# Third buffer for the one-hot bit loads, and the hidden-layer norm scaling moved from VectorE to ScalarE

A Trainium2 kernel in raw Bass, reviewed for correctness before it was run.

## The reference

~~~python
import numpy as np
import jax
import jax.numpy as jnp
def _softmax(x, axis=-1):
    return jax.nn.softmax(x, axis=axis)
def _gelu(x):
    return jax.nn.gelu(x, approximate=True)
def _silu(x):
    return jax.nn.silu(x)
def _sigmoid(x):
    return jax.nn.sigmoid(x)
def _layernorm(x, axis=-1, eps=1e-05):
    m = jnp.mean(x, axis=axis, keepdims=True)
    v = jnp.var(x, axis=axis, keepdims=True)
    return (x - m) / jnp.sqrt(v + eps)
def _scatter_add(tgt, idx, src, axis=0):
    return tgt.at[idx].add(src)
def _segment_sum(src, seg, n):
    return jax.ops.segment_sum(src, seg, n)
kernel_name = 'mk_gnn_resnorm_d1_gnn_r32_bbb970'
def setup_inputs(seed: int=0):
    np.random.seed(seed)
    _w = jnp.asarray
    def _rec_inputs():
        import jax
        import jax.numpy as jnp
        _gk = jax.random.key(seed)
        x = -0.000202 + 1 * jax.random.normal(jax.random.fold_in(_gk, 1), (3125, 64), jnp.float32)
        _s = jax.random.randint(jax.random.fold_in(_gk, 2), (50000,), 0, 3125, jnp.int32)
        _d = jax.random.randint(jax.random.fold_in(_gk, 3), (50000,), 0, 3125, jnp.int32)
        _loop = jnp.arange(3125, dtype=jnp.int32)
        src = jnp.concatenate([_s, _d, _loop])
        dst = jnp.concatenate([_d, _s, _loop])
        _o = jnp.argsort(dst, stable=True)
        src = src[_o]
        dst = dst[_o]
        edge_attr_64 = -5.16925e-05 + 1.00005 * jax.random.normal(jax.random.fold_in(_gk, 11), (103125, 64), jnp.float32)
        return (x, src, dst, edge_attr_64)
    x, src, dst, edge_attr_64 = _rec_inputs()
    def _L0_gnn_setup():
        import jax, jax.numpy as jnp
        import numpy as np
        N = 3125
        E = 50000
        C = 64
        H = 64
        L = 4
        EPS_MSG = 1e-07
        LN_EPS = 1e-05
        def _layernorm(x, g, b):
            mu = jnp.mean(x, axis=-1, keepdims=True)
            var = jnp.mean(jnp.square(x - mu), axis=-1, keepdims=True)
            return (x - mu) * jax.lax.rsqrt(var + LN_EPS) * g + b
        def _genconv(h, edge_attr, src, dst, w1, b1, g1, bb1, w2, b2, t):
            msg = jax.nn.relu(h[src] + edge_attr) + EPS_MSG
            m = msg * t
            seg_max = jax.lax.stop_gradient(jax.ops.segment_max(m, dst, num_segments=N))
            ex = jnp.exp(m - seg_max[dst])
            denom = jax.ops.segment_sum(ex, dst, num_segments=N)
            alpha = ex / (denom[dst] + 1e-16)
            agg = jax.ops.segment_sum(msg * alpha, dst, num_segments=N)
            out = h + agg
            z = jax.nn.relu(_layernorm(out @ w1 + b1, g1, bb1))
            return z @ w2 + b2
        key = jax.random.key(seed)
        ks = jax.random.split(key, 16)
        s = 0.05
        return {'x': jax.random.normal(ks[0], (N, C), jnp.float32), 'edge_index': jax.random.randint(ks[1], (2, E), 0, N, jnp.int32), 'edge_attr': jax.random.normal(ks[2], (E, C), jnp.float32), 'enc_node_w': jax.random.normal(ks[3], (C, H), jnp.float32) * s, 'enc_node_b': jnp.zeros((H,), jnp.float32), 'enc_edge_w': jax.random.normal(ks[4], (C, H), jnp.float32) * s, 'enc_edge_b': jnp.zeros((H,), jnp.float32), 'ln_g': jnp.ones((L, H), jnp.float32), 'ln_b': jnp.zeros((L, H), jnp.float32), 'mlp1_w': jax.random.normal(ks[5], (L, H, 2 * H), jnp.float32) * s, 'mlp1_b': jnp.zeros((L, 2 * H), jnp.float32), 'mlp_ln_g': jnp.ones((L, 2 * H), jnp.float32), 'mlp_ln_b': jnp.zeros((L, 2 * H), jnp.float32), 'mlp2_w': jax.random.normal(ks[6], (L, 2 * H, H), jnp.float32) * s, 'mlp2_b': jnp.zeros((L, H), jnp.float32), 't': jnp.ones((L,), jnp.float32)}
    _L0_gnn_all = _L0_gnn_setup()
    _L0_gnn_in = {k: v for k, v in _L0_gnn_all.items() if k in ('enc_node_w', 'enc_node_b', 'enc_edge_w', 'enc_edge_b', 'ln_g', 'ln_b', 'mlp1_w', 'mlp1_b', 'mlp_ln_g', 'mlp_ln_b', 'mlp2_w', 'mlp2_b', 't')}
    del _L0_gnn_all
    return {'x': x, 'src': src, 'dst': dst, 'edge_attr_64': edge_attr_64, 'L0_gnn_enc_node_w': _L0_gnn_in['enc_node_w'], 'L0_gnn_enc_node_b': _L0_gnn_in['enc_node_b'], 'L0_gnn_enc_edge_w': _L0_gnn_in['enc_edge_w'], 'L0_gnn_enc_edge_b': _L0_gnn_in['enc_edge_b'], 'L0_gnn_ln_g': _L0_gnn_in['ln_g'], 'L0_gnn_ln_b': _L0_gnn_in['ln_b'], 'L0_gnn_mlp1_w': _L0_gnn_in['mlp1_w'], 'L0_gnn_mlp1_b': _L0_gnn_in['mlp1_b'], 'L0_gnn_mlp_ln_g': _L0_gnn_in['mlp_ln_g'], 'L0_gnn_mlp_ln_b': _L0_gnn_in['mlp_ln_b'], 'L0_gnn_mlp2_w': _L0_gnn_in['mlp2_w'], 'L0_gnn_mlp2_b': _L0_gnn_in['mlp2_b'], 'L0_gnn_t': _L0_gnn_in['t']}
def reference(x, src, dst, edge_attr_64, L0_gnn_enc_node_w, L0_gnn_enc_node_b, L0_gnn_enc_edge_w, L0_gnn_enc_edge_b, L0_gnn_ln_g, L0_gnn_ln_b, L0_gnn_mlp1_w, L0_gnn_mlp1_b, L0_gnn_mlp_ln_g, L0_gnn_mlp_ln_b, L0_gnn_mlp2_w, L0_gnn_mlp2_b, L0_gnn_t):
    import jax
    import jax.numpy as jnp
    def _L0_gnn_ref(x, edge_index, edge_attr, enc_node_w, enc_node_b, enc_edge_w, enc_edge_b, ln_g, ln_b, mlp1_w, mlp1_b, mlp_ln_g, mlp_ln_b, mlp2_w, mlp2_b, t):
        import jax, jax.numpy as jnp
        import numpy as np
        N = 3125
        E = 50000
        C = 64
        H = 64
        L = 4
        EPS_MSG = 1e-07
        LN_EPS = 1e-05
        def _layernorm(x, g, b):
            mu = jnp.mean(x, axis=-1, keepdims=True)
            var = jnp.mean(jnp.square(x - mu), axis=-1, keepdims=True)
            return (x - mu) * jax.lax.rsqrt(var + LN_EPS) * g + b
        def _genconv(h, edge_attr, src, dst, w1, b1, g1, bb1, w2, b2, t):
            msg = jax.nn.relu(h[src] + edge_attr) + EPS_MSG
            m = msg * t
            seg_max = jax.lax.stop_gradient(jax.ops.segment_max(m, dst, num_segments=N))
            ex = jnp.exp(m - seg_max[dst])
            denom = jax.ops.segment_sum(ex, dst, num_segments=N)
            alpha = ex / (denom[dst] + 1e-16)
            agg = jax.ops.segment_sum(msg * alpha, dst, num_segments=N)
            out = h + agg
            z = jax.nn.relu(_layernorm(out @ w1 + b1, g1, bb1))
            return z @ w2 + b2
        src, dst = (edge_index[0], edge_index[1])
        h = x @ enc_node_w + enc_node_b
        e = edge_attr @ enc_edge_w + enc_edge_b
        h = _genconv(h, e, src, dst, mlp1_w[0], mlp1_b[0], mlp_ln_g[0], mlp_ln_b[0], mlp2_w[0], mlp2_b[0], t[0])
        for i in range(1, L):
            z = jax.nn.relu(_layernorm(h, ln_g[i], ln_b[i]))
            h = h + _genconv(z, e, src, dst, mlp1_w[i], mlp1_b[i], mlp_ln_g[i], mlp_ln_b[i], mlp2_w[i], mlp2_b[i], t[i])
        return jax.nn.relu(_layernorm(h, ln_g[0], ln_b[0]))
    edge_index = jnp.stack([src, dst])
    x = _layernorm(x + _L0_gnn_ref(x, edge_index, edge_attr_64, L0_gnn_enc_node_w, L0_gnn_enc_node_b, L0_gnn_enc_edge_w, L0_gnn_enc_edge_b, L0_gnn_ln_g, L0_gnn_ln_b, L0_gnn_mlp1_w, L0_gnn_mlp1_b, L0_gnn_mlp_ln_g, L0_gnn_mlp_ln_b, L0_gnn_mlp2_w, L0_gnn_mlp2_b, L0_gnn_t), axis=-1)
    return x
_drawn_inputs = setup_inputs
def setup_inputs(seed=0):
    import zlib
    import numpy as np
    out = dict(_drawn_inputs(seed))
    spreads = {'L0_gnn_enc_node_b': (0.0, 0.1),
     'L0_gnn_enc_edge_b': (0.0, 0.1),
     'L0_gnn_ln_g': (1.0, 0.2),
     'L0_gnn_ln_b': (0.0, 0.1),
     'L0_gnn_mlp1_b': (0.0, 0.1),
     'L0_gnn_mlp_ln_g': (1.0, 0.2),
     'L0_gnn_mlp_ln_b': (0.0, 0.1),
     'L0_gnn_mlp2_b': (0.0, 0.1),
     'L0_gnn_t': (1.0, 0.6)}
    factors = {}
    for name, (base, spread) in spreads.items():
        noise = np.random.default_rng([zlib.crc32(name.encode()), seed]).standard_normal(out[name].shape)
        drawn = base * np.exp(spread * noise) if base else spread * noise
        out[name] = jnp.asarray(drawn.astype(out[name].dtype))
    for name, factor in factors.items():
        out[name] = (out[name] * factor).astype(out[name].dtype)
    return out
~~~

## The kernel before

This version passed the check below.

Parts that the change does not touch are left out, as marked.

~~~python
import concourse.bass as bass
from concourse import mybir
from contextlib import ExitStack
P = 128
F = 64
HID = 128
LAYERS = 4
NODES = 3125
EDGES = 103125
NT = -(-NODES // P)
NP_ROWS = NT * P
HALVES = 2
CH = 1024
KT = CH // P
BANK = 512
SLOTS = 3
XS = 4
SQ = 32
NSQ = CH // SQ
FB = F // SQ
NSTORE = P // SQ
EA = -(-EDGES // HALVES)
EB = EDGES - EA
COLS = -(-EA // BANK) * BANK
NBLK = -(-COLS // CH)
TAIL = [512, 512, 256, 128, 128]
WIDTHS = [CH] * ((COLS - sum(TAIL)) // CH) + TAIL
STARTS = [sum(WIDTHS[:_c]) for _c in range(len(WIDTHS))]
NCH = len(WIDTHS)
ROWS = P // HALVES
RC = COLS // ROWS
SKIP = (COLS - EA) // P
BOUNDARY_ROW = NBLK * CH * HALVES
ZERO_ROW = BOUNDARY_ROW + 1
TABLE_ROWS = BOUNDARY_ROW + 2
EPS_MSG = 1e-7
LN_EPS = 1e-5
BIG = 1.5e38
FAR = 1 << 20
GROUPS = [(0, 3), (3, 4), (7, 4), (11, 4), (15, 4), (19, 4), (23, 2)]
NG = len(GROUPS)
TG = 4
H0_GROUPS = [(0, 7), (7, 7), (14, 7), (21, 4)]
KEY_SLOTS = 3
KEEP_CHUNKS = 2
KEEP_SLOTS = 2
NKEEP = -(-NCH // KEEP_CHUNKS)
GB = 5
PIECES_1H = NT // GB
SPLIT = 2
PARTS = [(0, SPLIT), (SPLIT, PIECES_1H)]
HOT_SLOTS = 2
FIRST_CHOSEN = [c for c in range(NCH) if c % 2 == 0 and 4 <= c <= 48]
CHOSEN = [c for c in range(NCH) if (c % 2 == 0 or c % 8 == 5) and 4 <= c <= 48]
BANKS = sorted(set(FIRST_CHOSEN + CHOSEN))
NB1H = len(BANKS)
PART_SCALE = [2.0 ** 14, 2.0 ** 13, 2.0 ** 11, 2.0 ** 7, 2.0 ** -1]
BANK_COLS = HALVES * BANK
SUB = NB1H * BANK_COLS // P
assert ROWS * RC == COLS and sum(n for _, n in GROUPS) == NT and sum(n for _, n in H0_GROUPS) == NT
def width(c):
    return WIDTHS[c]
def tiles(c):
    return width(c) // P
def first_tile(c):
    return SKIP if c == 0 else 0
def chosen(layer):
    return FIRST_CHOSEN if layer == 0 else CHOSEN
# ... lines 69 to 84 left out
GATHERS_UP_TO = []
# ... lines 86 to 90 left out
def gnn_kernel(nc, x_nodes, x_t, dst_stream, src_tiles, src_banks, attr_t, enc_node_w, enc_node_b, enc_edge_w, enc_edge_b,
# ... lines 92 to 95 left out
    ALU, ACT, AX = mybir.AluOpType, mybir.ActivationFunctionType, mybir.AxisListType
# ... lines 97 to 101 left out
    with ExitStack() as ctx:
        def sb(name, shape, dt=f32):
            return ctx.enter_context(nc.sbuf_tensor(name, shape, dt))
        def slots(name, n, shape, dt=f32):
            return [sb(f"{name}{s}", shape, dt) for s in range(n)]
        def sem(name):
            return ctx.enter_context(nc.semaphore(name))
        def sems(name, n):
            return [sem(f"{name}{s}") for s in range(n)]
        ident = sb("ident", [P, P])
# ... lines 112 to 156 left out
        BW = BANK_COLS // 4
        HOT_WORDS = PIECES_1H * GB * BANK_COLS // 4
        N_SHARED, N_AGG, N_BITS = 4 * TG * HID + 4 * TG * F, NT * 2 * F, (PIECES_1H + 1) * BW
        between = sb("between", [P, N_SHARED + N_AGG + N_BITS])
        shared = between[:, 0:N_SHARED]
        agg = between[:, N_SHARED:N_SHARED + N_AGG].rearrange("p (t e) -> p t e", e=2 * F)
        hot = [one_hot, between[:, 0:HOT_WORDS].bitcast(fp8).rearrange("p (i k c) -> p i k c", i=PIECES_1H, k=GB)]
        def carve(at, n, inner):
            return shared[:, at:at + TG * inner * n].rearrange("p (s t e) -> p s t e", s=n, e=inner)
        hid_all, nb_all = carve(0, 2, HID), carve(4 * TG * HID, 2, F)
        hid, nb = [hid_all[:, s] for s in range(2)], [nb_all[:, s] for s in range(2)]
        hidT = [shared[:, (2 + s) * TG * HID:(3 + s) * TG * HID] for s in range(2)]
        z_rest = shared[:, 0:NT * F].rearrange("p (t f) -> p t f", f=F)
        bits_now = [shared[:, 0:N_BITS], between[:, N_SHARED + N_AGG:N_SHARED + N_AGG + N_BITS]]
        bits_words = [b.bitcast(i32) for b in bits_now]
        lane_bytes = [b[:, PIECES_1H * BW:(PIECES_1H + 1) * BW].bitcast(u8) for b in bits_now]
        lane_bits = [shared[:, (PIECES_1H + 1) * BW:(PIECES_1H + 1 + GB) * BW].bitcast(i32),
                     x_sb[:, :, :].rearrange("p t f -> p (t f)")[:, 0:GB * BW].bitcast(i32)]
        lane_miss = shared[:, (PIECES_1H + 1 + GB) * BW:(PIECES_1H + 2 + GB) * BW].bitcast(u8)
        node_in = slots("node_in", 2, [P, TG, F])
        inT = slots("inT", 2, [F + 1, TG * P])
        sq1 = [gath[1][:, s * TG * HID:(s + 1) * TG * HID].rearrange("p (t e) -> p t e", e=HID) for s in range(2)]
        sq2 = slots("sq2", 2, [P, TG, F])
        sq3 = [attr[2][:, s * TG * F:(s + 1) * TG * F].rearrange("p (t f) -> p t f", f=F) for s in range(2)]
        zn = slots("zn", 2, [P, TG, F])
        yn = [attr[s][:, 0:TG * F].rearrange("p (t f) -> p t f", f=F) for s in range(2)]
        var1, sd1, rstd1 = (slots(n, 2, [P, TG]) for n in ("var1", "sd1", "rstd1"))
        var2, sd2, rstd2 = (slots(n, 2, [P, TG]) for n in ("var2", "sd2", "rstd2"))
        var3, sd3, rstd3, mean3 = (slots(n, 2, [P, TG]) for n in ("var3", "sd3", "rstd3", "mean3"))
# ... lines 186 to 218 left out
        X = [ctx.enter_context(nc.psum_tensor(f"X{s}", [P, CH], f32)) for s in range(XS)]
        in_bank = [X[0][:, s * BANK:(s + 1) * BANK] for s in range(2)]
        hid_bank = [X[1][:, s * BANK:(s + 1) * BANK] for s in range(2)]
        turn_bank = [X[2][:, s * BANK:(s + 1) * BANK] for s in range(2)]
        conv_bank = [X[3][:, s * BANK:(s + 1) * BANK] for s in range(2)]
        def ends_at(layer):
            return X[(layer + 1) * NCH % XS][0:1, :]
        h0_bank = [in_bank[0], in_bank[1], hid_bank[0], hid_bank[1]]
        settled = sem("settled")
        x_landed, dst_landed, consts_landed, consts_set = sem("x_landed"), sem("dst_landed"), sem("consts_landed"), sem("consts_set")
        params_landed, t_landed, idx_landed, nodes_landed = sem("params_landed"), sem("t_landed"), sem("idx_landed"), sem("nodes_landed")
        pool_set, ident_set, zero_stored = sem("pool_set"), sem("ident_set"), sem("zero_stored")
        keep_ready, keep_stored, keep_landed = sem("keep_ready"), sem("keep_stored"), sems("keep_landed", KEEP_SLOTS)
        banks_landed, bits_steps, bits_ready, bits_stored = sem("banks_landed"), sem("bits_steps"), sem("bits_ready"), sem("bits_stored")
        bits_landed, off_lane, spread, built = sems("bits_landed", 2), sem("off_lane"), sem("spread"), sem("built")
        used, hot_stored, hot_landed = sem("used"), sems("hot_stored", len(PARTS)), [sems(f"hot_landed{s}_", len(PARTS)) for s in range(HOT_SLOTS)]
        split_steps, z_split, attr_used = sem("split_steps"), sem("z_split"), sem("attr_used")
        keys_stored, prep = sem("keys_stored"), sem("prep")
        diag_ready, bounds_ready, h0_ready, h0_copied = sem("diag_ready"), sem("bounds_ready"), sem("h0_ready"), sem("h0_copied")
        rows_found, keys_gathered = sem("rows_found"), sems("keys_gathered", KEY_SLOTS)
        keys_counted, counted_under, pos_ready = sem("keys_counted"), sem("counted_under"), sem("pos_ready")
        centred, weights_ready = sem("centred"), sem("weights_ready")
        z_ready, z_stored = sem("z_ready"), sem("z_stored")
        attr_landed, gathered, stored = sems("attr_landed", SLOTS), sems("gathered", SLOTS), sems("stored", 2)
        x_ready, msg_ready, tm_ready, pen_ready = sem("x_ready"), sem("msg_ready"), sem("tm_ready"), sem("pen_ready")
        first_max, run_max, last_max, shifted = sem("first_max"), sem("run_max"), sem("last_max"), sem("shifted")
        above_ready, exp_ready, below_ready, decay_ready = sem("above_ready"), sem("exp_ready"), sem("below_ready"), sem("decay_ready")
        weighted, den_ready, num_ready = sem("weighted"), sem("den_ready"), sem("num_ready")
        den_turned, rows_ready = sem("den_turned"), sem("rows_ready")
        ends_t, ends_shifted, ends_exped, ends_step = sem("ends_t"), sem("ends_shifted"), sem("ends_exped"), sem("ends_step")
        ends_ready, ends_stored = sem("ends_ready"), sem("ends_stored")
        agg_gathered = sems("agg_gathered", NG)
        nb_ready = sem("nb_ready")
        node_step, in_ready, in_t, in_copied = sem("node_step"), sem("in_ready"), sem("in_t"), sem("in_copied")
        hidden_ready, var1_ready, sd1_ready = sem("hidden_ready"), sem("var1_ready"), sem("sd1_ready")
        hid_ready, hid_t, hid_copied, conv_ready = sem("hid_ready"), sem("hid_t"), sem("hid_copied"), sem("conv_ready")
        h_added, var2_ready, sd2_ready = sem("h_added"), sem("var2_ready"), sem("sd2_ready")
        y_ready, var3_ready, sd3_ready, rstd3_ready = sem("y_ready"), sem("var3_ready"), sem("sd3_ready"), sem("rstd3_ready")
        fin_ready, out_stored = sem("fin_ready"), sem("out_stored")
        block = ctx.enter_context(nc.Block())
        N_X, N_DST, N_CONST, N_PARAM = 3, 6, 3, 7
        PREP_CHUNKS = range(1, 1 + NT)
        @block.sync
        def _(sp):
# ... lines 263 to 265 left out
            for h in range(HALVES):
                sp.dma_start(dnow[h * ROWS:(h + 1) * ROWS, :], dst_now[h]).then_inc(dst_landed, 16)
                sp.dma_start(dbef[h * ROWS:(h + 1) * ROWS, :], dst_before[h]).then_inc(dst_landed, 16)
                sp.dma_start(last_i[:, h:h + 1], dst_stream[h:h + 1, COLS:COLS + 1].broadcast_to([P, 1])).then_inc(dst_landed, 16)
            sp.dma_start(idx[:, :], src_tiles).then_inc(idx_landed, 16)
            sp.wait_ge(consts_set, 1)
# ... lines 272 to 281 left out
            def load_keep(k):
# ... lines 283 to 288 left out
                for h in range(HALVES):
                    sp.dma_start(keep8[k % KEEP_SLOTS][h * F:(h + 1) * F, 0:n],
                                 keep_stream[h][:, at:at + n].broadcast_to([F, n])).then_inc(keep_landed[k % KEEP_SLOTS], 16)
            def store_rows(layer, c, parts):
                g = layer * NCH + c
                blk, at = block_of(c)
                b0 = at // SQ
                n = NSQ - b0 if layer == 0 and c == NCH - 1 else width(c) // SQ
                sp.wait_ge(rows_ready, g + 1)
                for a in parts:
                    sp.dma_start(rows_by_chunk[blk, a, :, b0:b0 + n, :],
                                 rows[g % 2][a * SQ:(a + 1) * SQ, 0:n].rearrange("i b q j -> i b (q j)")).then_inc(stored[g % 2], 16)
            def load_bits(n):
                if n == 0:
                    sp.wait_ge(bits_stored, 16)
                    sp.wait_ge(z_split, 1)
                if n >= 2:
                    sp.wait_ge(built, (n - 1) * PIECES_1H)
                sp.dma_start(bits_now[n % 2].bitcast(u8).rearrange("p (r c) -> p r c", c=BANK_COLS),
                             bits_dram[:, n * BANK_COLS:(n + 1) * BANK_COLS].unsqueeze(0)
                             .broadcast_to([P, PIECES_1H + 1, BANK_COLS])).then_inc(bits_landed[n % 2], 16)
            def store_part(n, part):
                a, b = PARTS[part]
                sp.wait_ge(built, n * PIECES_1H + b)
                sp.dma_start(one_hot_dram[n * P:(n + 1) * P, a:b], one_hot[:, a:b]).then_inc(hot_stored[part], 16)
            load_attr(0)
            sp.wait_ge(consts_set, 4)
            sp.wait_ge(keep_ready, 1)
            for h in range(HALVES):
                sp.dma_start(keep_stream[h][:, 0:COLS].rearrange("o (r c) -> (o r) c", c=RC),
# ... lines 319 to 323 left out
            load_keep(0)
            sp.dma_start(tcol[:, :], t_in.broadcast_to([P, LAYERS])).then_inc(t_landed, 16)
            sp.wait_ge(keep_ready, 2)
            sp.dma_start(keys_dram, keys).then_inc(keys_stored, 16)
            load_attr(1)
            load_attr(2)
            for k in range(1, KEEP_SLOTS):
                load_keep(k)
            sp.wait_ge(rows_found, 1)
            sp.dma_start(src_i, src_banks).then_inc(banks_landed, 16)
            sp.wait_ge(bits_ready, 1)
            sp.dma_start(bits_dram.rearrange("r (q c) -> q r c", c=SUB), bits).then_inc(bits_stored, 16)
            load_bits(0)
            load_bits(1)
            sp.dma_start(w1[:, :, :], mlp1).then_inc(params_landed, 16)
            sp.dma_start(w2[:, :, :], mlp2_w).then_inc(params_landed, 16)
            sp.dma_start(b2[:, :, :], mlp2_b.broadcast_to([P, LAYERS, F])).then_inc(params_landed, 16)
            sp.dma_start(g1c[:, :], mlp_ln_g).then_inc(params_landed, 16)
            sp.dma_start(b1c[:, :], mlp_ln_b).then_inc(params_landed, 16)
            sp.dma_start(lng[:, :, :], ln_g.broadcast_to([P, LAYERS, F])).then_inc(params_landed, 16)
            sp.dma_start(lnb[:, :, :], ln_b.broadcast_to([P, LAYERS, F])).then_inc(params_landed, 16)
            sp.dma_start(rows_table[ZERO_ROW:ZERO_ROW + 1, :], zero_row[:, :]).then_inc(zero_stored, 16)
            loaded = 3
            for layer in range(LAYERS):
                for c in range(NCH):
                    g = layer * NCH + c
                    if c % KEEP_CHUNKS == 0 and c < NCH - KEEP_CHUNKS and layer * NKEEP + c // KEEP_CHUNKS >= 1:
                        load_keep(layer * NKEEP + c // KEEP_CHUNKS + KEEP_SLOTS - 1)
                    while loaded <= min(g + SLOTS + 2, (layer + 1) * NCH + SLOTS - 1, LAYERS * NCH - 1):
                        load_attr(loaded)
                        loaded += 1
                    if layer == 0:
                        for part in (1, 0):
                            n = bank_of(c + 2 + (part == 0))
                            if n is not None:
                                store_part(n, part)
                        n = bank_of(c + 2)
                        if n is not None and n + 2 < NB1H:
                            load_bits(n + 2)
                    if layer == LAYERS - 1 and c == 0:
                        sp.wait_ge(built, NB1H * PIECES_1H)
                        sp.dma_start(x_sb[:, :, :], x_nodes).then_inc(nodes_landed, 16)
                    store_rows(layer, c, range(NSTORE if c < NCH - 1 else NSTORE // 2))
                sp.wait_ge(ends_ready, layer + 1)
                sp.dma_start(rows_table[BOUNDARY_ROW:BOUNDARY_ROW + 1, :],
                             ends_row[:, :, :, :].rearrange("o f q j -> o (f q j)")).then_inc(ends_stored, 16)
                if layer < LAYERS - 1:
                    load_keep((layer + 1) * NKEEP)
                    for i, (t, n) in enumerate(GROUPS):
                        sp.wait_ge(z_ready, layer * NG + i + 1)
                        sp.dma_start(z_rows[:, t:t + n, :], z_sb[:, t:t + n, :]).then_inc(z_stored, 16)
# ... lines 375 to 437 left out
        def _(pe):
            pe.wait_ge(x_landed, 16 * N_X)
            pe.wait_ge(consts_set, 3)
            for i, (t0, n) in enumerate(H0_GROUPS):
                for t in range(t0, t0 + n):
                    last = nc.tensor.matmul(h0_bank[i][:, (t - t0) * F:(t - t0 + 1) * F], xT[:, t * P:(t + 1) * P],
                                            enc_node[:, :], start=True, stop=True)
                last.then_inc(h0_ready, 1)
            pe.wait_ge(diag_ready, 1)
            nc.tensor.matmul(conv_bank[0][:, 0:P], ones[:, :], diag[:, :], start=True, stop=True).then_inc(bounds_ready, 1)
# ... lines 448 to 450 left out
            def edge_product(layer, c):
# ... lines 452 to 456 left out
                for b in range(0, width(c), BANK):
                    last = nc.tensor.matmul(X[g % XS][:, b:b + BANK], enc_edge2[:, :], attr[s][:, b:b + BANK],
                                            start=True, stop=False)
                last.then_inc(attr_used, 1)
            def add_by_one_hot(layer, c, part):
                x = X[(layer * NCH + c) % XS]
# ... lines 463 to 469 left out
                for i in range(*PARTS[part]):
                    if layer == 0:
                        pe.wait_ge(built, bank_of(c) * PIECES_1H + i + 1)
                    for k in range(GB):
                        for third in range(3):
                            for h in range(HALVES):
                                last = nc.tensor.matmul(x[h * F:(h + 1) * F, BANK:CH], z_parts[:, i * GB + k, third, :],
                                                        bank[:, i, k, h * BANK:(h + 1) * BANK], start=False,
                                                        stop=(i * GB + k == NT - 1 and third == 2))
                    last.then_inc(used, 1)
            def add_rows(layer, c):
                g = layer * NCH + c
                s = g % SLOTS
                pe.wait_ge(gathered[s], 16 * GATHERS_UP_TO[g])
                for k in range(gathered_tiles(layer, c)):
                    last = nc.tensor.matmul(X[g % XS][:, k * P:(k + 1) * P], gath[s][:, k * P:(k + 1) * P], ident[:, :],
                                            is_transpose=True, start=False,
                                            stop=((k + 1) * P % BANK == 0 or k + 1 == tiles(c)))
                last.then_inc(x_ready, 1)
            def turn_z(q, i, n):
                if q >= 2:
# ... lines 491 to 494 left out
            def turn_in(q, n):
                pe.wait_ge(in_ready, q + 1)
                for k in range(n):
                    last = nc.tensor.matmul(in_bank[q % 2][0:F, k * P:(k + 1) * P], node_in[q % 2][:, k, :], ident[:, :],
                                            is_transpose=True, start=False, stop=k == n - 1)
                last.then_inc(in_t, 1)
            def hidden(q, i, n, layer):
                pe.wait_ge(in_copied, q + 1)
                for k in range(n):
                    last = nc.tensor.matmul(hid_bank[q % 2][:, k * HID:(k + 1) * HID], inT[q % 2][:, k * P:(k + 1) * P],
                                            w1[:, layer, :], start=True, stop=True)
                last.then_inc(hidden_ready, 1)
            def turn_hid(q, i, n):
                pe.wait_ge(hid_ready, q + 1)
                for k in range(n):
                    last = nc.tensor.transpose(turn_bank[q % 2][:, k * P:(k + 1) * P], hid[q % 2][:, k, :], ident[:, :])
                last.then_inc(hid_t, 1)
            def convolve(q, i, n, layer):
                pe.wait_ge(hid_copied, q + 1)
                for k in range(n):
                    last = nc.tensor.matmul(conv_bank[q % 2][:, k * F:(k + 1) * F], hidT[q % 2][:, k * P:(k + 1) * P],
                                            w2[:, layer, :], start=True, stop=True)
                last.then_inc(conv_ready, 1)
            for layer in range(LAYERS):
                if layer > 0:
# ... lines 520 to 536 left out
                for n in range(2):
                    last = nc.tensor.matmul(ends_at(layer)[:, (n + 1) * P:(n + 2) * P], state[g % 2][:, n, w - 1:w], ident[:, :],
                                            start=True, stop=True)
                last.then_inc(ends_t, 1)
                pe.wait_ge(ends_ready, layer + 1)
                if layer == 0:
# ... lines 543 to 557 left out
        def _(act):
            def penalties(layer, c):
# ... lines 560 to 566 left out
                nc.scalar.activation(decay[s][:, 0:w], keep8[k % KEEP_SLOTS][:, at:at + w], ACT.Copy,
                                     scale=BIG, bias=-BIG).then_inc(pen_ready, 1)
            def messages(layer, c):
                g = layer * NCH + c
# ... lines 571 to 573 left out
                if g >= SLOTS:
                    act.wait_ge(weighted, g - SLOTS + 1)
                nc.scalar.activation(msg[s][:, 0:w], X[g % XS][:, 0:w], ACT.Relu, bias=edge_bias[:, :]).then_inc(msg_ready, 1)
                act.wait_ge(msg_ready, g + 1)
                nc.scalar.activation(X[g % XS][:, 0:w], msg[s][:, 0:w], ACT.Copy, scale=tcol[:, layer:layer + 1])\
                    .then_inc(tm_ready, 1)
            def exponents(layer, c):
# ... lines 581 to 585 left out
                act.wait_ge(shifted, g + 1)
                nc.scalar.activation(r, x, ACT.Relu).then_inc(above_ready, 1)
                nc.scalar.activation(x, x, ACT.Relu, scale=-1.0).then_inc(below_ready, 1)
                act.wait_ge(above_ready, g + 1)
                nc.scalar.activation(r, r, ACT.Exp, scale=-1.0).then_inc(decay_ready, 1)
                act.wait_ge(below_ready, g + 1)
                nc.scalar.activation(x, x, ACT.Exp, scale=-1.0).then_inc(exp_ready, 1)
            def spread_lanes(n, ks):
                if ks[0] == 0:
                    act.wait_ge(bits_landed[n % 2], 16 * (n // 2 + 1))
                    if n > 0:
                        act.wait_ge(spread, GB * n)
                    nc.scalar.activation(lane_miss, lane_bytes[n % 2], ACT.Abs, bias=lane_off[:, :]).then_inc(off_lane, 1)
                    act.wait_ge(off_lane, n + 1)
                    if n > 1:
                        act.wait_ge(built, (n - 1) * PIECES_1H)
                for k in ks:
                    nc.scalar.activation(lane_bits[n % 2][:, k * BW:(k + 1) * BW].bitcast(u8), lane_miss, ACT.Relu,
                                         bias=bit_value[:, k:k + 1], scale=-float(4 << k)).then_inc(spread, 1)
            def count_keys(i):
                if i == 0:
                    act.wait_ge(rows_found, 1)
# ... lines 608 to 615 left out
            def load_part(layer, j, part):
                a, b = PARTS[part]
                if layer == 1:
                    act.wait_ge(hot_stored[part], 16 * NB1H)
                if j >= HOT_SLOTS:
                    act.wait_ge(used, pieces_before(layer, CHOSEN[j - HOT_SLOTS]) + b)
# ... lines 622 to 634 left out
            def copy_in(q, n):
                act.wait_ge(in_t, q + 1)
                nc.scalar.activation(inT[q % 2][0:F, 0:n * P], in_bank[q % 2][0:F, 0:n * P], ACT.Copy).then_inc(in_copied, 1)
            def square_hidden(q, n):
                act.wait_ge(hidden_ready, q + 1)
                for k in range(n):
                    last = nc.scalar.activation(sq1[q % 2][:, k, :], hid_bank[q % 2][:, k * HID:(k + 1) * HID], ACT.Square,
                                                accum_out=var1[q % 2][:, k:k + 1])
                last.then_inc(var1_ready, 1)
            def deviation(count, ready, var, sd, n, scale, done):
                act.wait_ge(ready, count)
                nc.scalar.activation(sd[:, 0:n], var[:, 0:n], ACT.Sqrt, bias=eps_col[:, :], scale=scale).then_inc(done, 1)
            def copy_hid(q, n, layer):
                act.wait_ge(hid_t, q + 1)
                nc.scalar.activation(hidT[q % 2][:, 0:n * P], turn_bank[q % 2][:, 0:n * P], ACT.Relu,
                                     bias=b1c[:, layer:layer + 1], scale=g1c[:, layer:layer + 1]).then_inc(hid_copied, 1)
            def square_y(i, n):
                act.wait_ge(y_ready, i + 1)
                for k in range(n):
                    last = nc.scalar.activation(sq3[i % 2][:, k, :], yn[i % 2][:, k, :], ACT.Square, accum_out=var3[i % 2][:, k:k + 1])
                last.then_inc(var3_ready, 1)
            def write_out(i, t, n):
                act.wait_ge(rstd3_ready, i + 1)
                for k in range(n):
                    last = nc.scalar.activation(x_sb[:, t + k, :], yn[i % 2][:, k, :], ACT.Copy, scale=rstd3[i % 2][:, k:k + 1])
                last.then_inc(fin_ready, 1)
            for i, (t, n) in enumerate(H0_GROUPS):
                act.wait_ge(h0_ready, i + 1)
# ... lines 663 to 666 left out
            for layer in range(LAYERS):
# ... lines 668 to 704 left out
                if layer == 0:
                    act.wait_ge(params_landed, 16 * N_PARAM)
                denominators(layer, 0)
                for i in range(NG + 3):
                    q = layer * NG + i
                    if 1 <= i <= NG:
                        deviation(q, var1_ready, var1[(q - 1) % 2], sd1[(q - 1) % 2], GROUPS[i - 1][1], 1.0 / HID, sd1_ready)
                    if i < NG:
                        copy_in(q, GROUPS[i][1])
                    if 2 <= i <= NG + 1:
                        deviation(q - 1, var2_ready, var2[(q - 2) % 2], sd2[(q - 2) % 2], GROUPS[i - 2][1], 1.0 / F, sd2_ready)
                    if 1 <= i <= NG:
                        copy_hid(q - 1, GROUPS[i - 1][1], layer)
                    if i + 1 < NG:
                        denominators(layer, i + 1)
                    if layer == LAYERS - 1 and i >= 3:
                        square_y(i - 3, GROUPS[i - 3][1])
                        deviation(i - 2, var3_ready, var3[(i - 3) % 2], sd3[(i - 3) % 2], GROUPS[i - 3][1], 1.0 / F, sd3_ready)
                    if i < NG:
                        square_hidden(q, GROUPS[i][1])
                    if layer == LAYERS - 1 and i >= 3:
                        write_out(i - 3, *GROUPS[i - 3])
        @block.vector
        def _(dve):
# ... lines 729 to 755 left out
            v.tensor_tensor(keepc[:, :], dnow[:, :], dbef[:, :], ALU.is_equal).then_inc(keep_ready, 1)
            v.tensor_scalar(keys, dnow[:, :], sign[:, :], None, ALU.mult).then_inc(keep_ready, 1)
            dve.wait_ge(ident_set, 2)
            dve.wait_ge(keep_ready, 2)
            v.tensor_scalar(diag[:, :], ident[:, :], keys[:, 0:1], None, ALU.mult).then_inc(diag_ready, 1)
            dve.wait_ge(pool_set, 1)
            p.link(v.tensor_copy(node_f[:, :], node_i[:, :]))
# ... lines 763 to 855 left out
            def find_bits():
# ... lines 857 to 867 left out
                for k in range(1, GB):
                    d.link(v.tensor_scalar(factor, blk, float(k), 1.0, ALU.is_ge, ALU.add))
                    d.link(v.tensor_tensor(power, power, factor, ALU.mult))
                for i in range(PIECES_1H):
                    ins = v.scalar_tensor_tensor(out=bits[:, i, :], in0=five, scalar=float(i), in1=power,
                                                 op0=ALU.is_equal, op1=ALU.mult)
                    if i < PIECES_1H - 1:
                        d.link(ins)
                    else:
                        ins.then_inc(bits_ready, 1)
            def build_part(n, part):
                a, b = PARTS[part]
                if part == 0:
                    dve.wait_ge(bits_landed[n % 2], 16 * (n // 2 + 1))
                    dve.wait_ge(spread, GB * (n + 1))
                if n > 0:
                    if BANKS[n - 1] in FIRST_CHOSEN:
                        dve.wait_ge(used, pieces_before(0, BANKS[n - 1]) + b)
                    dve.wait_ge(hot_stored[part], 16 * n)
                for i in range(a, b):
                    v.tensor_tensor(one_hot[:, i].rearrange("p k c -> p (k c)").bitcast(i32).rearrange("p (k c) -> p k c", k=GB),
                                    lane_bits[n % 2].rearrange("p (k c) -> p k c", k=GB),
                                    bits_words[n % 2][:, i * BW:(i + 1) * BW].unsqueeze(1).broadcast_to([P, GB, BW]), ALU.bitwise_and)\
                        .then_inc(built, 1)
            def find_positions():
                dve.wait_ge(keys_counted, NT)
                dve.wait_ge(rows_found, 1)
                p.link(v.tensor_tensor(cnt_eq[:, :], cnt_le[:, :], cnt_eq[:, :], ALU.subtract))
                p.mark(v.tensor_scalar(cnt_eq[:, :], cnt_eq[:, :], 1.0, None, ALU.min))
                p.mark(v.tensor_scalar(cnt_le[:, :], cnt_le[:, :], 0.5, 0.5 * RC, ALU.mult, ALU.add))
                p.mark(v.tensor_scalar(in_b[:, :], row_f[:, :], float(ROWS), None, ALU.is_ge))
                p.link(v.tensor_scalar(pos_f[:, :], row_f[:, :], float(RC), -1.0, ALU.mult, ALU.add))
                p.link(v.tensor_tensor(pos_f[:, :], pos_f[:, :], cnt_le[:, :], ALU.add))
# ... lines 901 to 937 left out
            def merge_ends(layer):
                at = ends_at(layer)
                dve.wait_ge(ends_t, 2 * layer + 2)
                dve.wait_ge(ends_exped, layer + 1)
                ns.mark(v.tensor_tensor(ends_w[:, 0, :], at[:, P:2 * P], ends_exp[:, :], ALU.mult))
                ns.link(v.tensor_tensor(ends_w[:, 1, :], at[:, 2 * P:3 * P], ends_exp[:, :], ALU.mult))
                v.tensor_tensor(ends_row[:, :, :, :].rearrange("o f q j -> o q f j"),
                                ends_w[:, :, 0:F].rearrange("o q (f j) -> o q f j", f=FB),
                                ends_w[:, :, F:P].rearrange("o q (f j) -> o q f j", f=FB), ALU.add).then_inc(ends_ready, 1)
            def root(count, ready, sd, rstd, n):
                dve.wait_ge(ready, count)
                ns.link(v.reciprocal(rstd[:, 0:n], sd[:, 0:n]))
            def scaled(dst, src, rstd, n, size):
                return v.tensor_tensor(dst, src, rstd[:, 0:n].unsqueeze(2).broadcast_to([P, n, size]), ALU.mult)
            def nodes(layer):
                final = layer == LAYERS - 1
                for i in range(NG + 3 if final else NG + 2):
                    q = layer * NG + i
                    if i < NG:
                        t, n = GROUPS[i]
                        s = q % 2
                        dve.wait_ge(nb_ready, q + 1)
                        dve.wait_ge(agg_gathered[i], 16 * n * (layer + 1))
                        ns.mark(v.reciprocal(nb[s][:, 0:n, :], nb[s][:, 0:n, :]))
                        inverted = ns.n
                    if 1 <= i <= NG:
                        m, r = GROUPS[i - 1][1], (q - 1) % 2
                    if i < NG:
                        dve.wait_ge(node_step, inverted)
                        v.tensor_tensor(node_in[s][:, 0:n, :].rearrange("p t (f j) -> p t f j", f=FB), agg_parts[:, t:t + n, :, 1, :],
                                        nb[s][:, 0:n, :].rearrange("p t (f j) -> p t f j", f=FB), ALU.mult).then_inc(in_ready, 1)
                    if 1 <= i <= NG:
                        root(q, sd1_ready, sd1[r], rstd1[r], m)
                        scaled(hid[r][:, 0:m, :], hid_bank[r][:, 0:m * HID].rearrange("p (k e) -> p k e", k=m), rstd1[r], m, HID)\
                            .then_inc(hid_ready, 1)
                    if 2 <= i <= NG + 1:
                        (t2, n2), s2 = GROUPS[i - 2], (q - 2) % 2
                        dve.wait_ge(conv_ready, q - 1)
                        v.tensor_tensor(h_sb[:, t2:t2 + n2, :], h_sb[:, t2:t2 + n2, :],
                                        conv_bank[s2][:, 0:n2 * F].rearrange("p (t f) -> p t f", f=F), ALU.add).then_inc(h_added, 1)
                    if 2 <= i <= NG + 1:
                        dve.wait_ge(h_added, q - 1)
                        for k in range(n2):
                            last = v.scalar_tensor_tensor(out=sq2[s2][:, k, :], in0=h_sb[:, t2 + k, :], scalar=1.0, in1=h_sb[:, t2 + k, :],
                                                          op0=ALU.mult, op1=ALU.mult, accum_out=var2[s2][:, k:k + 1])
                        last.then_inc(var2_ready, 1)
                    if final and i >= 3 and i - 3 < NG:
                        n3, s3 = GROUPS[i - 3][1], (i - 3) % 2
                        dve.wait_ge(sd3_ready, i - 2)
                        v.reciprocal(rstd3[s3][:, 0:n3], sd3[s3][:, 0:n3]).then_inc(rstd3_ready, 1)
                    if 2 <= i <= NG + 1:
                        root(q - 1, sd2_ready, sd2[s2], rstd2[s2], n2)
# ... lines 990 to 1033 left out
def kernel(x, src, dst, edge_attr_64, L0_gnn_enc_node_w, L0_gnn_enc_node_b, L0_gnn_enc_edge_w, L0_gnn_enc_edge_b,
# ... lines 1035 to 1084 left out
    args = [nc.dram_tensor(k, a.shape, mybir.dt.from_np(a.dtype), kind="ExternalInput").ap() for k, a in arrays.items()]
    f32 = mybir.dt.float32
    args.append(nc.dram_tensor("z_table", (NP_ROWS, F), f32).ap())
    args.append(nc.dram_tensor("rows_table", (TABLE_ROWS, 2 * F), f32).ap())
    args.append(nc.dram_tensor("keep_dram", (HALVES, COLS), mybir.dt.uint8).ap())
    args.append(nc.dram_tensor("keys_dram", (P, RC), f32).ap())
    args.append(nc.dram_tensor("bits_dram", (PIECES_1H + 1, NB1H * BANK_COLS), mybir.dt.uint8).ap())
    args.append(nc.dram_tensor("one_hot_dram", (NB1H * P, PIECES_1H, GB, BANK_COLS), mybir.dt.float8e5).ap())
    args.append(nc.dram_tensor("y_out", (NODES, F), f32, kind="ExternalOutput").ap())
# ... lines 1094 to 1097 left out
~~~

## The change

The layer-0 one-hot construction gets a third landing buffer, so each bank's bit rows can be prefetched one bank further ahead of the VectorE build. In the node phase, VectorE now computes only the reciprocal of the hidden layer's deviation. ScalarE applies it, reading the hidden product from PSUM with a per-partition scale and writing `hid` for the transpose. This takes a wide PSUM-source multiply and one self-wait per group off VectorE.

~~~diff
--- before.py
+++ after.py
@@ -49,8 +49,9 @@
 PIECES_1H = NT // GB
 SPLIT = 2
 PARTS = [(0, SPLIT), (SPLIT, PIECES_1H)]
 HOT_SLOTS = 2
+BIT_SLOTS = 3
 FIRST_CHOSEN = [c for c in range(NCH) if c % 2 == 0 and 4 <= c <= 48]
 CHOSEN = [c for c in range(NCH) if (c % 2 == 0 or c % 8 == 5) and 4 <= c <= 48]
 BANKS = sorted(set(FIRST_CHOSEN + CHOSEN))
 NB1H = len(BANKS)
@@ -166,9 +167,9 @@
         hid_all, nb_all = carve(0, 2, HID), carve(4 * TG * HID, 2, F)
         hid, nb = [hid_all[:, s] for s in range(2)], [nb_all[:, s] for s in range(2)]
         hidT = [shared[:, (2 + s) * TG * HID:(3 + s) * TG * HID] for s in range(2)]
         z_rest = shared[:, 0:NT * F].rearrange("p (t f) -> p t f", f=F)
-        bits_now = [shared[:, 0:N_BITS], between[:, N_SHARED + N_AGG:N_SHARED + N_AGG + N_BITS]]
+        bits_now = [shared[:, 0:N_BITS], between[:, N_SHARED + N_AGG:N_SHARED + N_AGG + N_BITS], sb("bits_third", [P, N_BITS])[:, :]]
         bits_words = [b.bitcast(i32) for b in bits_now]
         lane_bytes = [b[:, PIECES_1H * BW:(PIECES_1H + 1) * BW].bitcast(u8) for b in bits_now]
         lane_bits = [shared[:, (PIECES_1H + 1) * BW:(PIECES_1H + 1 + GB) * BW].bitcast(i32),
                      x_sb[:, :, :].rearrange("p t f -> p (t f)")[:, 0:GB * BW].bitcast(i32)]
@@ -229,9 +230,9 @@
         params_landed, t_landed, idx_landed, nodes_landed = sem("params_landed"), sem("t_landed"), sem("idx_landed"), sem("nodes_landed")
         pool_set, ident_set, zero_stored = sem("pool_set"), sem("ident_set"), sem("zero_stored")
         keep_ready, keep_stored, keep_landed = sem("keep_ready"), sem("keep_stored"), sems("keep_landed", KEEP_SLOTS)
         banks_landed, bits_steps, bits_ready, bits_stored = sem("banks_landed"), sem("bits_steps"), sem("bits_ready"), sem("bits_stored")
-        bits_landed, off_lane, spread, built = sems("bits_landed", 2), sem("off_lane"), sem("spread"), sem("built")
+        bits_landed, off_lane, spread, built = sems("bits_landed", BIT_SLOTS), sem("off_lane"), sem("spread"), sem("built")
         used, hot_stored, hot_landed = sem("used"), sems("hot_stored", len(PARTS)), [sems(f"hot_landed{s}_", len(PARTS)) for s in range(HOT_SLOTS)]
         split_steps, z_split, attr_used = sem("split_steps"), sem("z_split"), sem("attr_used")
         keys_stored, prep = sem("keys_stored"), sem("prep")
         diag_ready, bounds_ready, h0_ready, h0_copied = sem("diag_ready"), sem("bounds_ready"), sem("h0_ready"), sem("h0_copied")
@@ -249,9 +250,9 @@
         ends_ready, ends_stored = sem("ends_ready"), sem("ends_stored")
         agg_gathered = sems("agg_gathered", NG)
         nb_ready = sem("nb_ready")
         node_step, in_ready, in_t, in_copied = sem("node_step"), sem("in_ready"), sem("in_t"), sem("in_copied")
-        hidden_ready, var1_ready, sd1_ready = sem("hidden_ready"), sem("var1_ready"), sem("sd1_ready")
+        hidden_ready, var1_ready, sd1_ready, rstd1_ready = sem("hidden_ready"), sem("var1_ready"), sem("sd1_ready"), sem("rstd1_ready")
         hid_ready, hid_t, hid_copied, conv_ready = sem("hid_ready"), sem("hid_t"), sem("hid_copied"), sem("conv_ready")
         h_added, var2_ready, sd2_ready = sem("h_added"), sem("var2_ready"), sem("sd2_ready")
         y_ready, var3_ready, sd3_ready, rstd3_ready = sem("y_ready"), sem("var3_ready"), sem("sd3_ready"), sem("rstd3_ready")
         fin_ready, out_stored = sem("fin_ready"), sem("out_stored")
@@ -301,13 +302,13 @@
             def load_bits(n):
                 if n == 0:
                     sp.wait_ge(bits_stored, 16)
                     sp.wait_ge(z_split, 1)
-                if n >= 2:
-                    sp.wait_ge(built, (n - 1) * PIECES_1H)
-                sp.dma_start(bits_now[n % 2].bitcast(u8).rearrange("p (r c) -> p r c", c=BANK_COLS),
+                if n >= BIT_SLOTS:
+                    sp.wait_ge(built, (n - BIT_SLOTS + 1) * PIECES_1H)
+                sp.dma_start(bits_now[n % BIT_SLOTS].bitcast(u8).rearrange("p (r c) -> p r c", c=BANK_COLS),
                              bits_dram[:, n * BANK_COLS:(n + 1) * BANK_COLS].unsqueeze(0)
-                             .broadcast_to([P, PIECES_1H + 1, BANK_COLS])).then_inc(bits_landed[n % 2], 16)
+                             .broadcast_to([P, PIECES_1H + 1, BANK_COLS])).then_inc(bits_landed[n % BIT_SLOTS], 16)
             def store_part(n, part):
                 a, b = PARTS[part]
                 sp.wait_ge(built, n * PIECES_1H + b)
                 sp.dma_start(one_hot_dram[n * P:(n + 1) * P, a:b], one_hot[:, a:b]).then_inc(hot_stored[part], 16)
@@ -333,9 +334,10 @@
             sp.dma_start(src_i, src_banks).then_inc(banks_landed, 16)
             sp.wait_ge(bits_ready, 1)
             sp.dma_start(bits_dram.rearrange("r (q c) -> q r c", c=SUB), bits).then_inc(bits_stored, 16)
             load_bits(0)
-            load_bits(1)
+            for n in range(1, BIT_SLOTS):
+                load_bits(n)
             sp.dma_start(w1[:, :, :], mlp1).then_inc(params_landed, 16)
             sp.dma_start(w2[:, :, :], mlp2_w).then_inc(params_landed, 16)
             sp.dma_start(b2[:, :, :], mlp2_b.broadcast_to([P, LAYERS, F])).then_inc(params_landed, 16)
             sp.dma_start(g1c[:, :], mlp_ln_g).then_inc(params_landed, 16)
@@ -357,10 +359,10 @@
                             n = bank_of(c + 2 + (part == 0))
                             if n is not None:
                                 store_part(n, part)
                         n = bank_of(c + 2)
-                        if n is not None and n + 2 < NB1H:
-                            load_bits(n + 2)
+                        if n is not None and n + BIT_SLOTS < NB1H:
+                            load_bits(n + BIT_SLOTS)
                     if layer == LAYERS - 1 and c == 0:
                         sp.wait_ge(built, NB1H * PIECES_1H)
                         sp.dma_start(x_sb[:, :, :], x_nodes).then_inc(nodes_landed, 16)
                     store_rows(layer, c, range(NSTORE if c < NCH - 1 else NSTORE // 2))
@@ -591,12 +593,12 @@
                 act.wait_ge(below_ready, g + 1)
                 nc.scalar.activation(x, x, ACT.Exp, scale=-1.0).then_inc(exp_ready, 1)
             def spread_lanes(n, ks):
                 if ks[0] == 0:
-                    act.wait_ge(bits_landed[n % 2], 16 * (n // 2 + 1))
+                    act.wait_ge(bits_landed[n % BIT_SLOTS], 16 * (n // BIT_SLOTS + 1))
                     if n > 0:
                         act.wait_ge(spread, GB * n)
-                    nc.scalar.activation(lane_miss, lane_bytes[n % 2], ACT.Abs, bias=lane_off[:, :]).then_inc(off_lane, 1)
+                    nc.scalar.activation(lane_miss, lane_bytes[n % BIT_SLOTS], ACT.Abs, bias=lane_off[:, :]).then_inc(off_lane, 1)
                     act.wait_ge(off_lane, n + 1)
                     if n > 1:
                         act.wait_ge(built, (n - 1) * PIECES_1H)
                 for k in ks:
@@ -643,8 +645,14 @@
                 last.then_inc(var1_ready, 1)
             def deviation(count, ready, var, sd, n, scale, done):
                 act.wait_ge(ready, count)
                 nc.scalar.activation(sd[:, 0:n], var[:, 0:n], ACT.Sqrt, bias=eps_col[:, :], scale=scale).then_inc(done, 1)
+            def scale_hidden(q, n):
+                act.wait_ge(rstd1_ready, q + 1)
+                for k in range(n):
+                    last = nc.scalar.activation(hid[q % 2][:, k, :], hid_bank[q % 2][:, k * HID:(k + 1) * HID], ACT.Copy,
+                                                scale=rstd1[q % 2][:, k:k + 1])
+                last.then_inc(hid_ready, 1)
             def copy_hid(q, n, layer):
                 act.wait_ge(hid_t, q + 1)
                 nc.scalar.activation(hidT[q % 2][:, 0:n * P], turn_bank[q % 2][:, 0:n * P], ACT.Relu,
                                      bias=b1c[:, layer:layer + 1], scale=g1c[:, layer:layer + 1]).then_inc(hid_copied, 1)
@@ -710,8 +718,10 @@
                     if 1 <= i <= NG:
                         deviation(q, var1_ready, var1[(q - 1) % 2], sd1[(q - 1) % 2], GROUPS[i - 1][1], 1.0 / HID, sd1_ready)
                     if i < NG:
                         copy_in(q, GROUPS[i][1])
+                    if 1 <= i <= NG:
+                        scale_hidden(q - 1, GROUPS[i - 1][1])
                     if 2 <= i <= NG + 1:
                         deviation(q - 1, var2_ready, var2[(q - 2) % 2], sd2[(q - 2) % 2], GROUPS[i - 2][1], 1.0 / F, sd2_ready)
                     if 1 <= i <= NG:
                         copy_hid(q - 1, GROUPS[i - 1][1], layer)
@@ -877,18 +887,18 @@
                         ins.then_inc(bits_ready, 1)
             def build_part(n, part):
                 a, b = PARTS[part]
                 if part == 0:
-                    dve.wait_ge(bits_landed[n % 2], 16 * (n // 2 + 1))
+                    dve.wait_ge(bits_landed[n % BIT_SLOTS], 16 * (n // BIT_SLOTS + 1))
                     dve.wait_ge(spread, GB * (n + 1))
                 if n > 0:
                     if BANKS[n - 1] in FIRST_CHOSEN:
                         dve.wait_ge(used, pieces_before(0, BANKS[n - 1]) + b)
                     dve.wait_ge(hot_stored[part], 16 * n)
                 for i in range(a, b):
                     v.tensor_tensor(one_hot[:, i].rearrange("p k c -> p (k c)").bitcast(i32).rearrange("p (k c) -> p k c", k=GB),
                                     lane_bits[n % 2].rearrange("p (k c) -> p k c", k=GB),
-                                    bits_words[n % 2][:, i * BW:(i + 1) * BW].unsqueeze(1).broadcast_to([P, GB, BW]), ALU.bitwise_and)\
+                                    bits_words[n % BIT_SLOTS][:, i * BW:(i + 1) * BW].unsqueeze(1).broadcast_to([P, GB, BW]), ALU.bitwise_and)\
                         .then_inc(built, 1)
             def find_positions():
                 dve.wait_ge(keys_counted, NT)
                 dve.wait_ge(rows_found, 1)
@@ -946,10 +956,8 @@
                                 ends_w[:, :, F:P].rearrange("o q (f j) -> o q f j", f=FB), ALU.add).then_inc(ends_ready, 1)
             def root(count, ready, sd, rstd, n):
                 dve.wait_ge(ready, count)
                 ns.link(v.reciprocal(rstd[:, 0:n], sd[:, 0:n]))
-            def scaled(dst, src, rstd, n, size):
-                return v.tensor_tensor(dst, src, rstd[:, 0:n].unsqueeze(2).broadcast_to([P, n, size]), ALU.mult)
             def nodes(layer):
                 final = layer == LAYERS - 1
                 for i in range(NG + 3 if final else NG + 2):
                     q = layer * NG + i
@@ -966,11 +974,10 @@
                         dve.wait_ge(node_step, inverted)
                         v.tensor_tensor(node_in[s][:, 0:n, :].rearrange("p t (f j) -> p t f j", f=FB), agg_parts[:, t:t + n, :, 1, :],
                                         nb[s][:, 0:n, :].rearrange("p t (f j) -> p t f j", f=FB), ALU.mult).then_inc(in_ready, 1)
                     if 1 <= i <= NG:
-                        root(q, sd1_ready, sd1[r], rstd1[r], m)
-                        scaled(hid[r][:, 0:m, :], hid_bank[r][:, 0:m * HID].rearrange("p (k e) -> p k e", k=m), rstd1[r], m, HID)\
-                            .then_inc(hid_ready, 1)
+                        dve.wait_ge(sd1_ready, q)
+                        v.reciprocal(rstd1[r][:, 0:m], sd1[r][:, 0:m]).then_inc(rstd1_ready, 1)
                     if 2 <= i <= NG + 1:
                         (t2, n2), s2 = GROUPS[i - 2], (q - 2) % 2
                         dve.wait_ge(conv_ready, q - 1)
                         v.tensor_tensor(h_sb[:, t2:t2 + n2, :], h_sb[:, t2:t2 + n2, :],
~~~

## The check

The check is the build for the chip, then a run in the instruction-level simulator with its race detector on. The run must end, and the outputs must be finite and agree with the reference within bounds. The ways it can end:

A. it passes
B. a data race: two accesses to the same memory (SBUF, PSUM or DRAM) that nothing orders, a PSUM bank conflict among them
C. a semaphore race: a wait that different increments can meet, or an increment or clear that is not ordered with a wait and can change what the wait sees
D. deadlock or hang: instructions wait on each other for ever, whether the build finds the cycle, the simulator stops, or the run times out
E. NaN or inf turns up in an output or on the way
F. wrong values: finite, but they differ from the reference by more than the check allows
G. a read of memory that was never written or still holds another tile's data, or an access out of bounds
H. the build refuses the kernel: no space, an operand or instruction that the hardware rules do not allow, or a check of the builder such as low-precision accumulation
I. the chip stops the program with an error

## The review, before the run

**Bit buffers.** The sizes are `PIECES_1H` = 5, `BW` = 256 and `N_BITS` = 1536 words. `NB1H` is 29: 23 even chunks plus 5, 13, 21, 29, 37 and 45.
- Loads 0, 1 and 2 are issued up front. The loop then issues `load_bits(n + BIT_SLOTS)` for n = 0..25, which gives 3..28, so every bank is loaded once.
- Load n waits `built >= (n - 2) * 5`, meaning bank n-3, the slot's previous owner, is fully built. SP has just waited for the same count in `store_part(n - 3, 1)`, so no new blocking edge appears.
- ScalarE's read of `lane_bytes` is covered too. Building bank n-3 needs `spread >= GB * (n - 2)`, which follows that bank's `Abs`.
- Each `bits_landed[s]` has one DMA in flight. The wait `16 * (n // BIT_SLOTS + 1)` matches in both ScalarE and VectorE.
- `lane_bits` keeps two slots and its own `built >= (n - 1) * 5` guard, so mixing `% 2` and `% BIT_SLOTS` is consistent.
- Slot 0 still overlaps `z_rest`; `load_bits(0)` still waits for `z_split`. Slot 1 still overlaps the tail of `hot[1]`, which loads only after all banks are stored. Slot 2 is new memory.

**`rstd1`.** VectorE adds one increment per group and ScalarE waits `q + 1` with a global q, so 28 increments meet 28 waits. The write for group q-1 follows `sd1_ready >= q`, which ScalarE issues after `scale_hidden(q-3)`. VectorE's earlier `conv_ready` wait for group q-3 closes the same chain. `sd1` reuse is ordered because ScalarE itself waits for `rstd1_ready`.

**`hid`.** The write for group q-1 replaces group q-3. ScalarE already waited for that group's `hid_t` in `copy_hid` two steps earlier. `hid_ready` still rises once per group, now from ScalarE only.

**`hid` as part of `shared`.** Bits, `hot[1]` and `z_rest` alias it. ScalarE's first write follows `rstd1_ready`, which comes after VectorE's builds and PE's one-hot products. Later overwriters come after `conv_ready` or `hid_t`.

**PSUM.** `hid_bank[0]` and `hid_bank[1]` are separate 2 KiB banks. ScalarE reads one while PE may write the other. PE reuses a bank two groups later, after waiting for `hid_ready` in `turn_hid`. In the node phase, VectorE no longer touches these banks.

**`conv_bank` reuse.** This relied on VectorE finishing the `h_sb` add for group q-2 before it released group q. The release is now `rstd1_ready`, still later in VectorE order and after its own `h_added` wait, so the ordering survives.

**Lost self-wait.** `root` used to link here. For i < NG the `node_step` wait on `inverted` remains. At i = NG the only operations before the `h_added` wait are the reciprocal and an add on a different group of `h_sb`.

**Deadlock.** ScalarE's step is now `copy_in(q)`, `scale_hidden(q-1)`, `copy_hid(q-1)`. VectorE does `node_in(q)`, then the reciprocal for q-1, so it supplies them in that order. A cycle needs PE to run `turn_hid(q-1)` before `turn_in(q)`. PE's loop is not shown, but VectorE and ScalarE both put input work first, so that order is unlikely.

**Numerics and operands.** `ACT.Copy` with a `[P, 1]` scale is already used in `messages` and `write_out`. The Trainium skill's ScalarE page allows such pointer scales. Shapes match: `hid[q % 2][:, k, :]` and the bank slice are both `[P, 128]` fp32.

**Build.** About 111 semaphores become 113, below the 256 on the core, of which some are reserved. `scaled` is deleted; its only visible caller is replaced, though part of `nodes` is not shown. `bits_third` adds 6 KiB per partition. The skill's SBUF page gives about 208 KiB usable. The visible buffers plus guesses for the rest come to roughly 195 to 205 KB, so it probably fits without much room. This allocation deserves the least trust.

Chances: A 0.82, B 0.04, C 0.01, D 0.03, E 0.005, F 0.015, G 0.01, H 0.065, I 0.005.

Forecast: A

## The result

The version passed the check. It also gave the right result on a Trainium2 chip.

## Which parts matter

Each of these was run through the same check:

- the change without its part at lines 305 to 362 (from `if n >= 2:`) of the kernel before: deadlocked ("DeadlockException: Deadlock detected! / simulate(): machine quiescent with 40 timeline(s) still parked — deadlock: /   core 0 I-10334: parked on DeviceAcquire { device: Engine { engine: PE, component: WAIT_STAGE }, role: OTHER, parts: DeviceParts { mask: 65535, mode: 0 } }")

## Why

The version passed and gave the right result on a chip. One run leaves a part out, and it decides one point: the third bit buffer needs the loader and the readers to agree on the slot count. Every other slip below is argued from the code and was not run.

**Slot count.** In the whole change, SP loads bank n into `bits_now[n % BIT_SLOTS]` and raises `bits_landed[n % BIT_SLOTS]`. ScalarE and VectorE wait for `16 * (n // BIT_SLOTS + 1)` on the same semaphore. Banks 0 to 28 are each loaded once: 0 to 2 up front, then 3 to 28 in the loop.

**The run with the SP part left out deadlocked.** SP then kept `bits_landed[n % 2]`, while the readers used three slots.
- Taking `bank_of` as the index in `BANKS` = 4, 5, 6, 8, ..., SP issues loads 0 and 1 up front. It issues load 2 at c = 2 of layer 0. Only `bits_landed[0]` and `bits_landed[1]` ever rise.
- ScalarE's `spread_lanes` for bank 2 waits for `bits_landed[2] >= 16`, and so does VectorE's `build_part(2, 0)`. Nothing raises it, so `built` stays at 10 or below.
- Next in SP's order, at c = 3 and before load 3, `store_part(1, 1)` waits for `built >= 10` and then `store_part(2, 0)` for `built >= 12`. On PE, bank 2's first product waits for `built >= 11`.
- SP stands behind VectorE, PE behind VectorE and VectorE behind ScalarE, while ScalarE waits for an increment that no instruction makes.

The tool message names only a parked PE instruction, so this chain is read from the code.

**Reuse of a bit buffer.** `sp.wait_ge(built, (n - BIT_SLOTS + 1) * PIECES_1H)` holds load n until bank n-3 is built. Building it needs its `spread`, which follows ScalarE's read of `lane_bytes`. A threshold one bank lower, `(n - BIT_SLOTS) * PIECES_1H`, would not wait for the last reader of that slot. In the loop, `store_part(n - 3, 1)`, counted by the number n of the load, happens to wait for the right count just before, which would hide the slip (not run).

**`lane_bits`.** It still has two buffers and stays on `n % 2`, guarded by `act.wait_ge(built, (n - 1) * PIECES_1H)`. Changing it to `% BIT_SLOTS` would index past a two-entry list (not run).

**`rstd1`.** The self-link in `root` has become a cross-engine increment. VectorE raises `rstd1_ready` for q = 1 to 28, and `scale_hidden(q - 1)` waits for q. The old value is safe to overwrite: VectorE first waits for `sd1_ready >= q`, which ScalarE raises after `scale_hidden` of group q-3.

**Place of `scale_hidden`.** ScalarE calls it before `copy_hid(q - 1)`. `copy_hid` waits for `hid_t`, PE raises that after `hid_ready`, and `scale_hidden` now raises `hid_ready`. With the two calls swapped, ScalarE would wait on its own later work (not run).

**`hid_bank`.** PE reuses a bank two groups later, after `pe.wait_ge(in_copied, q + 1)`. ScalarE's `copy_in` for that later group stands after the `scale_hidden` that reads the bank.

**What stays open.** No run isolates the move of the scaling. The orderings that pass through PE's node loop, `bank_of` and the calls of `spread_lanes` rest partly on lines left out. The free SBUF that remains is not shown; the build accepted the extra 6 KiB.

## On a chip

A simulator pass alone would leave open whether ScalarE's new reads of `hid_bank` and the deeper prefetch hold under real engine and DMA timing. The version also gave the right result on a Trainium2 chip, which answers that for the timing of that run; this rests on the reported result and the code. Nothing shown says whether it became faster.

## The review in hindsight

The forecast was right. The deciding step was the match of loads to waits: bank numbers 0 to 28 against `16 * (n // BIT_SLOTS + 1)` in both readers, with `lane_bits` checked separately as still two deep. The run without SP's part confirms that this agreement is essential.

The place given the least trust, SBUF space for `bits_third`, turned out to fit. The visible code could not settle it, and the review said that its total included guesses.

One real gap is in the deadlock paragraph. It lists ScalarE's order as `copy_in(q)`, `scale_hidden(q-1)`, `copy_hid(q-1)`, and then looks at VectorE's order and at PE's order of `turn_hid` and `turn_in`. It does not say that `scale_hidden` must come before `copy_hid`, because ScalarE now feeds its own later wait through `hid_ready` and `hid_t`. The printed lines show that order, so the conclusion stands.

## What to carry to other kernels

When a ring of buffers gets another slot, check every place that picks a slot or counts its semaphore: loader, prologue, loop offset, reuse wait and each reader. In the run above the loader was left on the old modulus; by the code that leaves a semaphore that nobody raises, and the kernel deadlocked. Check rings of a different depth in the same function separately, since they must keep their own modulus.
